# A change to a kernel

A Trainium2 kernel in raw Bass. Each change is traced through the code before it is run; then its result is given, and at the end why.

## The inputs

From the reference program:

~~~python
kernel_name = 'mk_adaln_ffn_d1_seqx_r4_7d5846'
~~~

The reference program's inputs, by name, type and shape:

~~~text
x: float32 [64, 64, 1024]
cond_128: float32 [64, 128]
L0_cond_W0: float32 [128, 128]
L0_cond_b0: float32 [128]
L0_cond_W1: float32 [128, 128]
L0_cond_b1: float32 [128]
L0_cond_W2: float32 [128, 8]
L0_cond_b2: float32 [8]
L0_cond_weight: float32 [8, 64, 64, 1]
L0_cond_bias_k: float32 [8, 64]
L0_ffn_weight: float32 [1024, 1024]
L0_ffn_bias: float32 [1024]
L0_ffn_lora_A: float32 [3, 16, 1024]
L0_ffn_lora_B: float32 [3, 1024, 16]
L0_ffn_lora_start_indices: int32 [4]
~~~

## The kernel

This version passes the check below.

~~~python
from contextlib import ExitStack
import concourse.bass as bass
from concourse import mybir
BATCH = 64
CHAN = 64
HID = 1024
EMB = 128
NMIX = 8
NLORA = 3
RANK = 16
P = 128
NPAIR = P // CHAN
TILES = BATCH // NPAIR
KC = HID // P
HALF = 512
NH = HID // HALF
LR = NLORA * RANK
LOW = 64
SLOTS = 4
GROUP = 2
GROWS = GROUP * P
BANK_KC = HALF // P
NBANK = KC // BANK_KC
REP = P // NMIX
OG = CHAN // REP
COND_PARTS = {"cond": BATCH, "w0": P, "w1": P, "w2": NMIX, "b0": 1, "b1": 1}
DOWN_CHUNK = 1
FIRST_DOWN_CHUNK = 5
def adaln_ffn(nc, x, cond_pack, b2, mixw, bias_k, w_t, ffn_bias, lora_a_t, lora_b_t, starts, out):
    F32 = mybir.dt.float32
    F32R = mybir.dt.float32r
    I32 = mybir.dt.int32
    ALU = mybir.AluOpType
    ACT = mybir.ActivationFunctionType
    AX_X = mybir.AxisListType.X
    agg_b_dram = nc.dram_tensor("agg_b_scratch", [BATCH, CHAN], F32, kind="Internal").ap()
    ctx = ExitStack()
    with ctx:
        def sb(name, shape, dt=F32):
            return ctx.enter_context(nc.sbuf_tensor(name, shape, dt))
        def ps(name, shape):
            return ctx.enter_context(nc.psum_tensor(name, shape, F32))
        def sem(name):
            return ctx.enter_context(nc.semaphore(name))
        w_hi = sb("w_hi", [P, KC, HID], F32R)
        w_lo = sb("w_lo", [P, KC, HID], F32R)
        w_stage = sb("w_stage", [P, SLOTS, HID])
        x_tile = sb("x_tile", [P, SLOTS, HID])
        u_hi = sb("u_hi", [P, SLOTS // GROUP, KC, GROWS], F32R)
        u_lo = sb("u_lo", [P, SLOTS // GROUP, KC, GROWS], F32R)
        u_sum = sb("u_sum", [P, NBANK, BANK_KC, P])
        out_tile = sb("out_tile", [P, 2, HID])
        mix_blk = sb("mix_blk", [P, TILES, P])
        agg_b_all = sb("agg_b_all", [P, BATCH * CHAN])
        a_stage = sb("a_stage", [P, KC, LR])
        a_parts = sb("a_parts", [P, KC, P], F32R)
        b_stage = sb("b_stage", [P, HID])
        b_hi = sb("b_hi", [P, HID], F32R)
        b_lo = sb("b_lo", [P, HID], F32R)
        t_low_a = sb("t_low_a", [LR, GROWS])
        t_sum = sb("t_sum", [LR, GROWS])
        t_masked = sb("t_masked", [LR, GROWS])
        t_parts = sb("t_parts", [P, 2, GROWS], F32R)
        cond_all = sb("cond_all", [P, sum(COND_PARTS.values())])
        cond_part, at = {}, 0
        for name, width in COND_PARTS.items():
            cond_part[name] = cond_all[:, at:at + width]
            at += width
        warm = sb("warm", [P, 1])
        b2_sb = sb("b2_sb", [BATCH, NMIX])
        h1 = sb("h1", [P, BATCH])
        h2 = sb("h2", [P, BATCH])
        logits = sb("logits", [BATCH, NMIX])
        top = sb("top", [BATCH, 1])
        neg_top = sb("neg_top", [BATCH, 1])
        expd = sb("expd", [BATCH, NMIX])
        exp_sum = sb("exp_sum", [BATCH, 1])
        exp_inv = sb("exp_inv", [BATCH, 1])
        att_rep = sb("att_rep", [BATCH, REP, NMIX])
        att_diag = sb("att_diag", [P, REP, BATCH])
        diag = sb("diag", [P, REP])
        ident = sb("ident", [BATCH, BATCH])
        mixw_sb = sb("mixw_sb", [P, OG, 2, CHAN])
        bias_k_sb = sb("bias_k_sb", [NMIX, CHAN])
        agg_b_sb = sb("agg_b_sb", [BATCH, CHAN])
        starts_i = sb("starts_i", [LR, 2], I32)
        starts_f = sb("starts_f", [LR, 2])
        batch_i = sb("batch_i", [LR, BATCH], I32)
        batch_f = sb("batch_f", [LR, BATCH])
        want = sb("want", [LR, 2])
        mask_a = sb("mask_a", [LR, BATCH])
        mask_b = sb("mask_b", [LR, BATCH])
        mask = sb("mask", [LR, BATCH])
        out_ps = [[ps(f"out_ps{i}{h}", [P, HALF]) for h in range(NH)] for i in range(2)]
        mix_ps = [ps(f"mix_ps{h}", [P, BANK_KC, P]) for h in range(NBANK)]
        t_ps = ps("t_ps", [P, GROWS])
        cond_ps = ps("cond_ps", [P, HALF])
        setup_ps = [out_ps[0][0], out_ps[0][1], out_ps[1][0], out_ps[1][1]]
        x_in = [sem(f"x_in{s}") for s in range(SLOTS)]
        w_in = [sem(f"w_in{s}") for s in range(SLOTS)]
        cond_in = sem("cond_in")
        b2_in = sem("b2_in")
        warm_ready = sem("warm_ready")
        warmed = sem("warmed")
        mixw_in = sem("mixw_in")
        bias_k_in = sem("bias_k_in")
        starts_in = sem("starts_in")
        a_in = sem("a_in")
        b_in = sem("b_in")
        consts_begun = sem("consts_begun")
        diag_made = sem("diag_made")
        ident_made = sem("ident_made")
        want_made = sem("want_made")
        b_cleared = sem("b_cleared")
        h1_summed = sem("h1_summed")
        h1_ready = sem("h1_ready")
        h2_summed = sem("h2_summed")
        h2_ready = sem("h2_ready")
        logits_summed = sem("logits_summed")
        logits_ready = sem("logits_ready")
        top_ready = sem("top_ready")
        exp_ready = sem("exp_ready")
        soft = sem("soft")
        att_ready = sem("att_ready")
        att_t_summed = sem("att_t_summed")
        diag_ready = sem("diag_ready")
        agg_b_summed = sem("agg_b_summed")
        agg_b_ready = sem("agg_b_ready")
        agg_b_out = sem("agg_b_out")
        agg_b_in = [sem(f"agg_b_in{n}") for n in range(2)]
        mixw_summed = sem("mixw_summed")
        mixw_used = sem("mixw_used")
        blk_cleared = sem("blk_cleared")
        blk_even = sem("blk_even")
        blk_odd = sem("blk_odd")
        starts_ready = sem("starts_ready")
        mask_parts = sem("mask_parts")
        mask_ready = sem("mask_ready")
        parts_cleared = sem("parts_cleared")
        w_hi_ready = sem("w_hi_ready")
        w_lo_ready = sem("w_lo_ready")
        a_hi_ready = sem("a_hi_ready")
        a_lo_ready = sem("a_lo_ready")
        b_hi_ready = sem("b_hi_ready")
        b_lo_ready = sem("b_lo_ready")
        mix_done = sem("mix_done")
        u_summed = sem("u_summed")
        u_hi_ready = sem("u_hi_ready")
        u_lo_ready = sem("u_lo_ready")
        t_done = sem("t_done")
        t_low_copied = sem("t_low_copied")
        t_summed = sem("t_summed")
        t_masked_ready = sem("t_masked_ready")
        t_hi_ready = sem("t_hi_ready")
        t_lo_ready = sem("t_lo_ready")
        tile_done = sem("tile_done")
        tile_added = sem("tile_added")
        stored = [sem(f"stored{i}") for i in range(2)]
        block = ctx.enter_context(nc.Block())
        def all_steps(engine, step):
            for s in range(SLOTS):
                step(s, s)
            with engine.Fori(1, TILES // SLOTS - 1) as turn:
                for s in range(SLOTS):
                    step(turn * SLOTS + s, s)
            for s in range(SLOTS):
                step(TILES - SLOTS + s, s)
        def is_first(j, count):
            return isinstance(j, int) and j < count
        def has_next(j):
            return not isinstance(j, int) or j + GROUP < TILES
        @block.sync
        def _(sp):
            sp.dma_start(cond_all[:], cond_pack).then_inc(cond_in, 16)
            sp.dma_start(b2_sb[:], b2.to_broadcast([BATCH, NMIX])).then_inc(b2_in, 16)
            sp.dma_start(bias_k_sb[:], bias_k).then_inc(bias_k_in, 16)
            for half in range(2):
                sp.dma_start(mixw_sb[:, :, half, :], mixw).then_inc(mixw_in, 16)
            def load_w(c):
                if c >= SLOTS:
                    sp.wait_ge(w_hi_ready, c - SLOTS + 1)
                    sp.wait_ge(w_lo_ready, c - SLOTS + 1)
                sp.dma_start(w_stage[:, c % SLOTS, :], w_t[c]).then_inc(w_in[c % SLOTS], 16)
            for c in range(SLOTS):
                load_w(c)
            for s in range(GROUP):
                sp.dma_start(x_tile[:, s, :], x[s]).then_inc(x_in[s], 16)
            def spread_agg_b(n, lo, hi):
                sp.dma_start(agg_b_all[:, lo * CHAN:hi * CHAN],
                             agg_b_dram[lo:hi, :].rearrange("(a b) c -> a (b c)", a=1)
                             .to_broadcast([P, (hi - lo) * CHAN])).then_inc(agg_b_in[n], 16)
            sp.wait_ge(agg_b_ready, 1)
            sp.dma_start(agg_b_dram, agg_b_sb[:]).then_inc(agg_b_out, 16)
            sp.wait_ge(agg_b_out, 16)
            spread_agg_b(0, 0, SLOTS * NPAIR)
            for s in range(GROUP, SLOTS):
                sp.dma_start(x_tile[:, s, :], x[s]).then_inc(x_in[s], 16)
            for c in range(SLOTS, KC):
                load_w(c)
            spread_agg_b(1, SLOTS * NPAIR, BATCH)
            def step(j, s):
                sp.wait_ge(tile_added, j + 1)
                sp.dma_start(out[j], out_tile[:, s % 2, :]).then_inc(stored[s % 2], 16)
                if not isinstance(j, int) or j + SLOTS < TILES:
                    sp.dma_start(x_tile[:, s, :], x[j + SLOTS]).then_inc(x_in[s], 16)
            all_steps(sp, step)
            for i in range(2):
                sp.wait_ge(stored[i], 16 * TILES // 2)
        @block.gpsimd
        def _(pool):
            pool.memset(diag[:], 1.0).then_inc(consts_begun, 1)
            pool.wait_ge(consts_begun, 1)
            pool.affine_select(out=diag[:], in_=diag[:], compare_op=ALU.is_ge, fill=0.0, base=0,
                               pattern=[[-NMIX, REP]], channel_multiplier=1).then_inc(consts_begun, 1)
            pool.wait_ge(consts_begun, 2)
            pool.affine_select(out=diag[:], in_=diag[:], compare_op=ALU.is_ge, fill=0.0, base=NMIX - 1,
                               pattern=[[NMIX, REP]], channel_multiplier=-1).then_inc(diag_made, 1)
            pool.memset(ident[:], 0.0).then_inc(consts_begun, 1)
            pool.wait_ge(consts_begun, 3)
            pool.affine_select(out=ident[:], in_=ident[:], compare_op=ALU.not_equal, fill=1.0, base=0,
                               pattern=[[-1, BATCH]], channel_multiplier=1).then_inc(ident_made, 1)
            pool.memset(b_stage[:], 0.0).then_inc(b_cleared, 1)
            pool.dma_start(starts_i[:, 0:1], starts[2:3, :].to_broadcast([LR, 1])).then_inc(starts_in, 16)
            pool.dma_start(starts_i[0:RANK, 1:2], starts[1:2, :].to_broadcast([RANK, 1])).then_inc(starts_in, 16)
            pool.dma_start(starts_i[RANK:LR, 1:2], starts[3:4, :].to_broadcast([LR - RANK, 1])).then_inc(starts_in, 16)
            pool.dma_start(a_stage[:], lora_a_t).then_inc(a_in, 16)
            pool.wait_ge(b_cleared, 1)
            pool.dma_start(b_stage[0:LR, :], lora_b_t).then_inc(b_in, 16)
            pool.dma_start(b_stage[LR:LR + 1, :], ffn_bias).then_inc(b_in, 16)
            pool.dma_start(b_stage[LOW:LOW + LR, :], lora_b_t).then_inc(b_in, 16)
            pool.memset(a_parts[:].bitcast(F32), 0.0).then_inc(parts_cleared, 1)
            pool.wait_ge(parts_cleared, 1)
            pool.memset(t_parts[32:LOW, :, :].bitcast(F32), 1.0).then_inc(parts_cleared, 1)
            pool.wait_ge(parts_cleared, 2)
            pool.memset(t_parts[P - 32:P, :, :].bitcast(F32), 0.0).then_inc(parts_cleared, 1)
            pool.wait_ge(parts_cleared, 3)
            pool.iota(batch_i[:], [[1, BATCH]], 0, 0).then_inc(want_made, 1)
            pool.memset(want[:], 1.0).then_inc(consts_begun, 1)
            pool.wait_ge(consts_begun, 4)
            pool.affine_select(out=want[:, 0:1], in_=want[:, 0:1], compare_op=ALU.is_ge, fill=0.0,
                               base=RANK - 1, pattern=[[0, 1]], channel_multiplier=-1).then_inc(want_made, 1)
            pool.affine_select(out=want[:, 1:2], in_=want[:, 1:2], compare_op=ALU.is_ge, fill=0.0,
                               base=-RANK, pattern=[[0, 1]], channel_multiplier=1).then_inc(consts_begun, 1)
            pool.wait_ge(consts_begun, 5)
            pool.affine_select(out=want[:, 1:2], in_=want[:, 1:2], compare_op=ALU.is_ge, fill=0.0,
                               base=2 * RANK - 1, pattern=[[0, 1]], channel_multiplier=-1).then_inc(want_made, 1)
        @block.scalar
        def _(act):
            act.wait_ge(warm_ready, 1)
            act.activation(warm[:, 0:1], warm[:, 0:1], ACT.Gelu).then_inc(warmed, 1)
            act.wait_ge(h1_summed, 1)
            act.activation(h1[:], cond_ps[:, 0:BATCH], ACT.Gelu, bias=cond_part["b0"]).then_inc(h1_ready, 1)
            act.wait_ge(h2_summed, 1)
            act.activation(h2[:], cond_ps[:, BATCH:2 * BATCH], ACT.Gelu, bias=cond_part["b1"]).then_inc(h2_ready, 1)
            act.wait_ge(warmed, 1)
            act.activation(warm[:, 0:1], warm[:, 0:1], ACT.Exp).then_inc(warmed, 1)
            act.wait_ge(top_ready, 1)
            act.activation(expd[:], logits[:], ACT.Exp, bias=neg_top[:, 0:1],
                           accum_out=exp_sum[:, 0:1]).then_inc(exp_ready, 1)
            act.wait_ge(agg_b_summed, 1)
            act.activation(agg_b_sb[:], cond_ps[0:BATCH, 256:256 + CHAN], ACT.Copy).then_inc(agg_b_ready, 1)
            def w_high(c):
                act.wait_ge(w_in[c % SLOTS], 16 * (c // SLOTS + 1))
                act.activation(w_hi[:, c, :], w_stage[:, c % SLOTS, :], ACT.Copy).then_inc(w_hi_ready, 1)
            def blk_odd_part(n):
                act.wait_ge(mixw_summed, n + 1)
                q, h = n // 2, n % 2
                lo = CHAN + q * REP + h * REP // 2
                act.activation(mix_blk[CHAN:P, :, lo:lo + REP // 2].rearrange("p t o -> p o t"),
                               setup_ps[n % 4][CHAN:P, :].rearrange("p (o t b) -> p o t b", b=2, t=TILES)[:, :, :, 1],
                               ACT.Copy).then_inc(blk_odd, 1)
            act.wait_ge(blk_cleared, 2)
            for n in range(2 * OG):
                blk_odd_part(n)
                if n in (2, 5):
                    w_high(n // 3)
            def u_high(j, s):
                for h in range(NBANK):
                    act.wait_ge(u_summed, NBANK * j + h + 1)
                    act.activation(u_hi[:, s // GROUP, h * BANK_KC:(h + 1) * BANK_KC, (s % GROUP) * P:(s % GROUP + 1) * P],
                                   u_sum[:, h, :, :], ACT.Copy).then_inc(u_hi_ready, 1)
            w_high(2)
            u_high(0, 0)
            w_high(3)
            u_high(1, 1)
            act.wait_ge(parts_cleared, 3)
            act.wait_ge(a_in, 16)
            act.activation(a_parts[:, :, 0:LR], a_stage[:], ACT.Copy).then_inc(a_hi_ready, 1)
            for c in range(SLOTS, KC):
                w_high(c)
            act.wait_ge(b_in, 48)
            act.activation(b_hi[:], b_stage[:], ACT.Copy).then_inc(b_hi_ready, 1)
            def step(j, s):
                if s % GROUP == 0:
                    g = j // GROUP
                    act.wait_ge(t_done, g + 1)
                    act.activation(t_low_a[:], t_ps[LOW:LOW + LR, :], ACT.Copy).then_inc(t_low_copied, 1)
                    act.wait_ge(t_masked_ready, g + 1)
                    act.activation(t_parts[0:LR, s // GROUP, :], t_masked[:], ACT.Copy).then_inc(t_hi_ready, 1)
                if has_next(j):
                    u_high(j + GROUP, (s + GROUP) % SLOTS)
            all_steps(act, step)
        @block.vector
        def _(dve):
            dve.memset(warm[:], 0.0).then_inc(warm_ready, 1)
            dve.memset(mix_blk[0:CHAN, :, CHAN:P], 0.0).then_inc(blk_cleared, 1)
            dve.memset(mix_blk[CHAN:P, :, 0:CHAN], 0.0).then_inc(blk_cleared, 1)
            def w_low(c):
                dve.wait_ge(w_hi_ready, c + 1)
                dve.tensor_tensor(w_lo[:, c, :], w_stage[:, c % SLOTS, :], w_hi[:, c, :].bitcast(F32),
                                  ALU.subtract).then_inc(w_lo_ready, 1)
            dve.wait_ge(logits_summed, 1)
            dve.wait_ge(b2_in, 16)
            dve.tensor_tensor(logits[:], cond_ps[0:BATCH, 128:128 + NMIX], b2_sb[:], ALU.add).then_inc(logits_ready, 1)
            dve.wait_ge(logits_ready, 1)
            dve.reduce_max(top[:], logits[:], AX_X).then_inc(soft, 1)
            dve.wait_ge(soft, 1)
            dve.tensor_scalar(neg_top[:], top[:], -1.0, None, ALU.mult).then_inc(top_ready, 1)
            dve.wait_ge(exp_ready, 1)
            dve.reciprocal(exp_inv[:], exp_sum[:]).then_inc(soft, 1)
            dve.wait_ge(soft, 2)
            dve.tensor_scalar(att_rep[:], expd[:].unsqueeze(1).to_broadcast([BATCH, REP, NMIX]),
                              exp_inv[:, 0:1], None, ALU.mult).then_inc(att_ready, 1)
            dve.wait_ge(att_t_summed, 1)
            dve.wait_ge(diag_made, 1)
            for h in range(2):
                groups = slice(h * REP // 2, (h + 1) * REP // 2)
                dve.tensor_tensor(att_diag[:, groups, :],
                                  cond_ps[:, 192:192 + BATCH].unsqueeze(1).to_broadcast([P, REP // 2, BATCH]),
                                  diag[:, groups].unsqueeze(2).to_broadcast([P, REP // 2, BATCH]),
                                  ALU.mult).then_inc(diag_ready, 1)
            for n in range(2 * OG):
                dve.wait_ge(mixw_summed, n + 1)
                q, h = n // 2, n % 2
                lo = q * REP + h * REP // 2
                dve.tensor_copy(mix_blk[0:CHAN, :, lo:lo + REP // 2].rearrange("p t o -> p o t"),
                                setup_ps[n % 4][0:CHAN, :].rearrange("p (o t b) -> p o t b", b=2, t=TILES)[:, :, :, 0]).then_inc(blk_even, 1)
                if n in (2, 5):
                    w_low(n // 3)
            def u_sums(j, s):
                for h in range(NBANK):
                    dve.wait_ge(mix_done, NBANK * j + h + 1)
                    if not is_first(j, 1):
                        dve.wait_ge(u_lo_ready, NBANK * (j - 1) + h + 1)
                    rows = agg_b_all[:, bass.ts(j, P)].unsqueeze(1).to_broadcast([P, BANK_KC, P])
                    dve.tensor_tensor(u_sum[:, h, :, :], mix_ps[h][:], rows, ALU.add).then_inc(u_summed, 1)
            def u_lows(j, s):
                for h in range(NBANK):
                    dve.wait_ge(u_hi_ready, NBANK * j + h + 1)
                    part = (slice(None), s // GROUP, slice(h * BANK_KC, (h + 1) * BANK_KC),
                            slice((s % GROUP) * P, (s % GROUP + 1) * P))
                    dve.tensor_tensor(u_lo[part], u_sum[:, h, :, :], u_hi[part].bitcast(F32),
                                      ALU.subtract).then_inc(u_lo_ready, 1)
            w_low(2)
            dve.wait_ge(agg_b_in[0], 16)
            u_sums(0, 0)
            u_lows(0, 0)
            w_low(3)
            u_sums(1, 1)
            u_lows(1, 1)
            dve.wait_ge(a_hi_ready, 1)
            dve.tensor_tensor(a_parts[:, :, LOW:LOW + LR], a_stage[:], a_parts[:, :, 0:LR].bitcast(F32),
                              ALU.subtract).then_inc(a_lo_ready, 1)
            for c in range(SLOTS, KC):
                w_low(c)
            dve.wait_ge(want_made, 3)
            dve.wait_ge(starts_in, 48)
            dve.tensor_copy(starts_f[:], starts_i[:]).then_inc(starts_ready, 1)
            dve.tensor_copy(batch_f[:], batch_i[:]).then_inc(starts_ready, 1)
            dve.wait_ge(starts_ready, 2)
            dve.tensor_scalar(mask_a[:], batch_f[:], starts_f[:, 0:1], want[:, 0:1], ALU.is_lt, ALU.is_equal).then_inc(mask_parts, 1)
            dve.tensor_scalar(mask_b[:], batch_f[:], starts_f[:, 1:2], want[:, 1:2], ALU.is_lt, ALU.is_equal).then_inc(mask_parts, 1)
            dve.wait_ge(mask_parts, 2)
            dve.tensor_tensor(mask[:], mask_a[:], mask_b[:], ALU.mult).then_inc(mask_ready, 1)
            dve.wait_ge(b_hi_ready, 1)
            dve.tensor_tensor(b_lo[:], b_stage[:], b_hi[:].bitcast(F32), ALU.subtract).then_inc(b_lo_ready, 1)
            def add_x(j, s):
                dve.wait_ge(tile_done, j + 1)
                if not is_first(j, 2):
                    dve.wait_ge(stored[s % 2], (j // 2) * 16 if isinstance(j, int) else (j - s % 2) * 8)
                for h in range(NH):
                    cols = slice(h * HALF, (h + 1) * HALF)
                    last = dve.tensor_tensor(out_tile[:, s % 2, cols], out_ps[s % 2][h][:], x_tile[:, s, cols], ALU.add)
                last.then_inc(tile_added, 1)
            def step(j, s):
                if not is_first(j, 1):
                    add_x(j - 1, (s - 1) % SLOTS)
                if s % GROUP == 0:
                    g = j // GROUP
                    dve.wait_ge(t_low_copied, g + 1)
                    if not is_first(j, 1):
                        dve.wait_ge(t_masked_ready, g)
                        dve.wait_ge(t_lo_ready, g)
                    dve.tensor_tensor(t_sum[:], t_ps[0:LR, :], t_low_a[:], ALU.add).then_inc(t_summed, 1)
                    dve.wait_ge(t_summed, g + 1)
                    own = mask[:, bass.ts(j // GROUP, GROUP * NPAIR)].unsqueeze(2).to_broadcast([LR, GROUP * NPAIR, CHAN])
                    dve.tensor_tensor(t_masked[:].rearrange("p (b c) -> p b c", c=CHAN),
                                      t_sum[:].rearrange("p (b c) -> p b c", c=CHAN), own,
                                      ALU.mult).then_inc(t_masked_ready, 1)
                    dve.wait_ge(t_hi_ready, g + 1)
                    dve.tensor_tensor(t_parts[LOW:LOW + LR, s // GROUP, :], t_masked[:],
                                      t_parts[0:LR, s // GROUP, :].bitcast(F32), ALU.subtract).then_inc(t_lo_ready, 1)
                if has_next(j):
                    if is_first(j, 3) and j == SLOTS - GROUP:
                        dve.wait_ge(agg_b_in[1], 16)
                    u_sums(j + GROUP, (s + GROUP) % SLOTS)
                    u_lows(j + GROUP, (s + GROUP) % SLOTS)
            all_steps(dve, step)
            add_x(TILES - 1, SLOTS - 1)
        @block.tensor
        def _(pe):
            pe.wait_ge(cond_in, 16)
            pe.matmul(cond_ps[:, 0:BATCH], cond_part["w0"], cond_part["cond"], start=True, stop=True).then_inc(h1_summed, 1)
            pe.wait_ge(h1_ready, 1)
            pe.matmul(cond_ps[:, BATCH:2 * BATCH], cond_part["w1"], h1[:], start=True, stop=True).then_inc(h2_summed, 1)
            pe.wait_ge(h2_ready, 1)
            pe.matmul(cond_ps[0:BATCH, 128:128 + NMIX], h2[:], cond_part["w2"], start=True, stop=True).then_inc(logits_summed, 1)
            pe.wait_ge(ident_made, 1)
            pe.wait_ge(att_ready, 1)
            pe.matmul(cond_ps[:, 192:192 + BATCH], att_rep[:].rearrange("b g k -> b (g k)"), ident[:],
                      start=True, stop=True).then_inc(att_t_summed, 1)
            pe.wait_ge(mixw_in, 32)
            for n in range(2 * OG):
                q, h = n // 2, n % 2
                if n < 2:
                    pe.wait_ge(diag_ready, h + 1)
                if n == 1:
                    pe.wait_ge(bias_k_in, 16)
                    pe.matmul(cond_ps[0:BATCH, 256:256 + CHAN], att_diag[0:NMIX, 0, :], bias_k_sb[:],
                              start=True, stop=True).then_inc(agg_b_summed, 1)
                if n >= 4:
                    pe.wait_ge(blk_even, n - 3)
                    pe.wait_ge(blk_odd, n - 3)
                pe.matmul(setup_ps[n % 4][:], mixw_sb[:, q, :, :].rearrange("p a i -> p (a i)"),
                          att_diag[:, h * REP // 2:(h + 1) * REP // 2, :].rearrange("p g b -> p (g b)"),
                          start=True, stop=True).then_inc(mixw_summed, 1)
            def mix_chunk(j, s, c):
                h, k = c // BANK_KC, c % BANK_KC
                if k == 0:
                    if c == 0:
                        if isinstance(j, int):
                            pe.wait_ge(x_in[s], 16 * (j // SLOTS + 1))
                        else:
                            pe.wait_ge(x_in[s], (j - s + SLOTS) * (16 // SLOTS))
                    if not is_first(j, 1):
                        pe.wait_ge(u_summed, NBANK * (j - 1) + h + 1)
                mm = pe.matmul(mix_ps[h][:, k, :], x_tile[:, s, c * P:(c + 1) * P], mix_blk[:, j, :],
                               start=True, stop=True)
                if k == BANK_KC - 1:
                    mm.then_inc(mix_done, 1)
            pe.wait_ge(blk_even, 2 * OG)
            pe.wait_ge(blk_odd, 2 * OG)
            for j in range(GROUP):
                for c in range(KC):
                    mix_chunk(j, j, c)
            def main_chunk(s, c, first_tile):
                lhs = (slice(None), s // GROUP, c, slice((s % GROUP) * P, (s % GROUP + 1) * P))
                if first_tile:
                    pe.wait_ge(w_hi_ready, c + 1)
                    pe.wait_ge(w_lo_ready, c + 1)
                for u_part, w_part in ((u_hi, w_hi), (u_hi, w_lo), (u_lo, w_hi)):
                    for h in range(NH):
                        pe.matmul(out_ps[s % 2][h][:], u_part[lhs], w_part[:, c, h * HALF:(h + 1) * HALF],
                                  start=(c == 0 and u_part is u_hi and w_part is w_hi), stop=False)
            def lora_down(g, parity):
                if not isinstance(g, int) or g > 0:
                    pe.wait_ge(t_summed, g)
                else:
                    pe.wait_ge(a_hi_ready, 1)
                    pe.wait_ge(a_lo_ready, 1)
                pe.wait_ge(u_lo_ready, NBANK * GROUP * (g + 1))
                for c in range(KC):
                    for u_part in (u_hi, u_lo):
                        mm = pe.matmul(t_ps[:], a_parts[:, c, :], u_part[:, parity, c, :],
                                       start=(c == 0 and u_part is u_hi), stop=(c == KC - 1 and u_part is u_lo))
                mm.then_inc(t_done, 1)
            def lora_up(j, s, first_tile):
                if first_tile:
                    pe.wait_ge(b_hi_ready, 1)
                    pe.wait_ge(b_lo_ready, 1)
                if s % GROUP == 0:
                    pe.wait_ge(t_hi_ready, j // GROUP + 1)
                    pe.wait_ge(t_lo_ready, j // GROUP + 1)
                lhs = t_parts[:, s // GROUP, (s % GROUP) * P:(s % GROUP + 1) * P]
                for part in (b_hi, b_lo):
                    for h in range(NH):
                        mm = pe.matmul(out_ps[s % 2][h][:], lhs, part[:, h * HALF:(h + 1) * HALF],
                                       start=False, stop=part is b_lo)
                mm.then_inc(tile_done, 1)
            def step(j, s):
                first_tile = is_first(j, 1)
                pe.wait_ge(u_lo_ready, NBANK * (j + 1))
                if not is_first(j, 2):
                    pe.wait_ge(tile_added, j - 1)
                for c in range(KC):
                    main_chunk(s, c, first_tile)
                    if c == (FIRST_DOWN_CHUNK if first_tile else DOWN_CHUNK) and s % GROUP == 0:
                        lora_down(j // GROUP, s // GROUP)
                    if c < KC // 2 and has_next(j):
                        for m in range(2):
                            mix_chunk(j + GROUP, (s + GROUP) % SLOTS, 2 * c + m)
                lora_up(j, s, first_tile)
            all_steps(pe, step)
def kernel(**inputs):
    import numpy as np
    import concourse.bacc as bacc
    from concourse.bass_utils import run_bass_kernel_spmd
    def layout(a, shape, axes):
        return np.ascontiguousarray(np.transpose(np.reshape(a, shape), axes))
    i = {name: np.asarray(a) for name, a in inputs.items()}
    arrays = {
        "x": i["x"].reshape(TILES, P, HID),
        "cond_pack": np.concatenate([
            np.transpose(i["cond_128"]), i["L0_cond_W0"], i["L0_cond_W1"], i["L0_cond_W2"],
            i["L0_cond_b0"].reshape(P, 1), i["L0_cond_b1"].reshape(P, 1)], axis=1),
        "b2": i["L0_cond_b2"].reshape(1, NMIX),
        "mixw": layout(i["L0_cond_weight"], (NMIX, OG, REP, CHAN), (2, 0, 1, 3)).reshape(P, OG, CHAN),
        "bias_k": i["L0_cond_bias_k"],
        "w_t": layout(i["L0_ffn_weight"], (HID, KC, P), (1, 2, 0)),
        "ffn_bias": i["L0_ffn_bias"].reshape(1, HID),
        "lora_a_t": layout(i["L0_ffn_lora_A"], (LR, KC, P), (2, 1, 0)),
        "lora_b_t": layout(i["L0_ffn_lora_B"], (NLORA, HID, RANK), (0, 2, 1)).reshape(LR, HID),
        "starts": i["L0_ffn_lora_start_indices"].reshape(NLORA + 1, 1),
    }
    arrays = {name: np.ascontiguousarray(a) for name, a in arrays.items()}
    nc = bacc.Bacc("TRN2", target_bir_lowering=False, num_devices=1)
    args = {name: nc.dram_tensor(f"in_{name}", a.shape, mybir.dt.from_np(a.dtype), kind="ExternalInput").ap()
            for name, a in arrays.items()}
    out = nc.dram_tensor("out", (TILES, P, HID), mybir.dt.float32, kind="ExternalOutput").ap()
    adaln_ffn(nc, out=out, **args)
    r = run_bass_kernel_spmd(nc, [{f"in_{name}": a for name, a in arrays.items()}], core_ids=[0])
    return r.results[0]["out"].reshape(BATCH, CHAN, HID)
~~~

## The check

Each version is built for the chip and then run in the instruction-level simulator with its race detector on. The run must end, and the outputs must be finite and agree with the reference within bounds. A version can fail by a data race, a semaphore race, a deadlock, NaN or inf, wrong values, a read of memory that it has not written, or a refusal by the build. The simulator fills memory that was never written with NaN and refuses most reads of bytes that still belong to an earlier tile. The race detector takes semaphore waits and drains, with what follows from them, as order. Queue order serves between TensorE's matmuls and transposes, except in the row-tile case below; on another engine it does not order a compute instruction's write after an earlier compute instruction's read, whatever the distance. It also counts as data races, when nothing orders them, two engines on one PSUM bank and 32-partition quadrant, reads included; two matmuls from different row tiles of one tiling mode into one bank and quadrant; and two Pool instructions in which different Q7 cores both read or both write the same 16 partitions, the cores being counted from each operand's start partition. A wait on an engine's compute instruction covers its earlier compute instructions. Most reads of SBUF or PSUM bytes last written under another tensor's name are refused, padding included.

## Change 1, to the kernel above

~~~diff
--- before.py
+++ after.py
@@ -22,7 +22,8 @@
 BANK_KC = HALF // P
 NBANK = KC // BANK_KC
 REP = P // NMIX
-OG = CHAN // REP
+OSET = REP // NPAIR
+OG = CHAN // OSET
 COND_PARTS = {"cond": BATCH, "w0": P, "w1": P, "w2": NMIX, "b0": 1, "b1": 1}
 DOWN_CHUNK = 1
 FIRST_DOWN_CHUNK = 5
@@ -77,10 +78,11 @@
         exp_sum = sb("exp_sum", [BATCH, 1])
         exp_inv = sb("exp_inv", [BATCH, 1])
         att_rep = sb("att_rep", [BATCH, REP, NMIX])
-        att_diag = sb("att_diag", [P, REP, BATCH])
+        att_t = sb("att_t", [NMIX, BATCH])
+        att_diag = sb("att_diag", [P, OSET, TILES])
         diag = sb("diag", [P, REP])
         ident = sb("ident", [BATCH, BATCH])
-        mixw_sb = sb("mixw_sb", [P, OG, 2, CHAN])
+        mixw_sb = sb("mixw_sb", [P, OG, NPAIR, CHAN])
         bias_k_sb = sb("bias_k_sb", [NMIX, CHAN])
         agg_b_sb = sb("agg_b_sb", [BATCH, CHAN])
         starts_i = sb("starts_i", [LR, 2], I32)
@@ -102,6 +104,7 @@
         b2_in = sem("b2_in")
         warm_ready = sem("warm_ready")
         warmed = sem("warmed")
+        mixw_cleared = sem("mixw_cleared")
         mixw_in = sem("mixw_in")
         bias_k_in = sem("bias_k_in")
         starts_in = sem("starts_in")
@@ -123,13 +126,13 @@
         soft = sem("soft")
         att_ready = sem("att_ready")
         att_t_summed = sem("att_t_summed")
+        att_t_ready = sem("att_t_ready")
         diag_ready = sem("diag_ready")
         agg_b_summed = sem("agg_b_summed")
         agg_b_ready = sem("agg_b_ready")
         agg_b_out = sem("agg_b_out")
         agg_b_in = [sem(f"agg_b_in{n}") for n in range(2)]
         mixw_summed = sem("mixw_summed")
-        mixw_used = sem("mixw_used")
         blk_cleared = sem("blk_cleared")
         blk_even = sem("blk_even")
         blk_odd = sem("blk_odd")
@@ -174,17 +177,18 @@
             sp.dma_start(cond_all[:], cond_pack).then_inc(cond_in, 16)
             sp.dma_start(b2_sb[:], b2.to_broadcast([BATCH, NMIX])).then_inc(b2_in, 16)
             sp.dma_start(bias_k_sb[:], bias_k).then_inc(bias_k_in, 16)
-            for half in range(2):
-                sp.dma_start(mixw_sb[:, :, half, :], mixw).then_inc(mixw_in, 16)
+            sp.wait_ge(mixw_cleared, 1)
+            for b in range(NPAIR):
+                sp.dma_start(mixw_sb[b * CHAN:(b + 1) * CHAN, :, b, :], mixw).then_inc(mixw_in, 16)
             def load_w(c):
                 if c >= SLOTS:
                     sp.wait_ge(w_hi_ready, c - SLOTS + 1)
                     sp.wait_ge(w_lo_ready, c - SLOTS + 1)
                 sp.dma_start(w_stage[:, c % SLOTS, :], w_t[c]).then_inc(w_in[c % SLOTS], 16)
-            for c in range(SLOTS):
-                load_w(c)
             for s in range(GROUP):
                 sp.dma_start(x_tile[:, s, :], x[s]).then_inc(x_in[s], 16)
+                load_w(s)
+            load_w(2)
             def spread_agg_b(n, lo, hi):
                 sp.dma_start(agg_b_all[:, lo * CHAN:hi * CHAN],
                              agg_b_dram[lo:hi, :].rearrange("(a b) c -> a (b c)", a=1)
@@ -193,9 +197,11 @@
             sp.dma_start(agg_b_dram, agg_b_sb[:]).then_inc(agg_b_out, 16)
             sp.wait_ge(agg_b_out, 16)
             spread_agg_b(0, 0, SLOTS * NPAIR)
+            load_w(3)
             for s in range(GROUP, SLOTS):
                 sp.dma_start(x_tile[:, s, :], x[s]).then_inc(x_in[s], 16)
-            for c in range(SLOTS, KC):
+                load_w(s + GROUP)
+            for c in range(KC - GROUP, KC):
                 load_w(c)
             spread_agg_b(1, SLOTS * NPAIR, BATCH)
             def step(j, s):
@@ -208,6 +214,8 @@
                 sp.wait_ge(stored[i], 16 * TILES // 2)
         @block.gpsimd
         def _(pool):
+            pool.memset(mixw_sb[:], 0.0).then_inc(mixw_cleared, 1)
+            pool.wait_ge(mixw_cleared, 1)
             pool.memset(diag[:], 1.0).then_inc(consts_begun, 1)
             pool.wait_ge(consts_begun, 1)
             pool.affine_select(out=diag[:], in_=diag[:], compare_op=ALU.is_ge, fill=0.0, base=0,
@@ -246,6 +254,9 @@
                                base=2 * RANK - 1, pattern=[[0, 1]], channel_multiplier=-1).then_inc(want_made, 1)
         @block.scalar
         def _(act):
+            def w_high(c):
+                act.wait_ge(w_in[c % SLOTS], 16 * (c // SLOTS + 1))
+                act.activation(w_hi[:, c, :], w_stage[:, c % SLOTS, :], ACT.Copy).then_inc(w_hi_ready, 1)
             act.wait_ge(warm_ready, 1)
             act.activation(warm[:, 0:1], warm[:, 0:1], ACT.Gelu).then_inc(warmed, 1)
             act.wait_ge(h1_summed, 1)
@@ -257,23 +268,22 @@
             act.wait_ge(top_ready, 1)
             act.activation(expd[:], logits[:], ACT.Exp, bias=neg_top[:, 0:1],
                            accum_out=exp_sum[:, 0:1]).then_inc(exp_ready, 1)
+            w_high(0)
+            act.wait_ge(att_t_summed, 1)
+            act.activation(att_t[:], cond_ps[0:NMIX, 192:192 + BATCH], ACT.Copy).then_inc(att_t_ready, 1)
             act.wait_ge(agg_b_summed, 1)
             act.activation(agg_b_sb[:], cond_ps[0:BATCH, 256:256 + CHAN], ACT.Copy).then_inc(agg_b_ready, 1)
-            def w_high(c):
-                act.wait_ge(w_in[c % SLOTS], 16 * (c // SLOTS + 1))
-                act.activation(w_hi[:, c, :], w_stage[:, c % SLOTS, :], ACT.Copy).then_inc(w_hi_ready, 1)
             def blk_odd_part(n):
                 act.wait_ge(mixw_summed, n + 1)
-                q, h = n // 2, n % 2
-                lo = CHAN + q * REP + h * REP // 2
-                act.activation(mix_blk[CHAN:P, :, lo:lo + REP // 2].rearrange("p t o -> p o t"),
-                               setup_ps[n % 4][CHAN:P, :].rearrange("p (o t b) -> p o t b", b=2, t=TILES)[:, :, :, 1],
+                lo = CHAN + n * 2 * OSET
+                act.activation(mix_blk[CHAN:P, :, lo:lo + 2 * OSET].rearrange("p t o -> p o t"),
+                               setup_ps[n][CHAN:P, :].rearrange("p (o t) -> p o t", t=TILES),
                                ACT.Copy).then_inc(blk_odd, 1)
             act.wait_ge(blk_cleared, 2)
-            for n in range(2 * OG):
+            for n in range(OG // 2):
                 blk_odd_part(n)
-                if n in (2, 5):
-                    w_high(n // 3)
+                if n == 1:
+                    w_high(1)
             def u_high(j, s):
                 for h in range(NBANK):
                     act.wait_ge(u_summed, NBANK * j + h + 1)
@@ -323,20 +333,20 @@
                               exp_inv[:, 0:1], None, ALU.mult).then_inc(att_ready, 1)
             dve.wait_ge(att_t_summed, 1)
             dve.wait_ge(diag_made, 1)
-            for h in range(2):
-                groups = slice(h * REP // 2, (h + 1) * REP // 2)
-                dve.tensor_tensor(att_diag[:, groups, :],
-                                  cond_ps[:, 192:192 + BATCH].unsqueeze(1).to_broadcast([P, REP // 2, BATCH]),
-                                  diag[:, groups].unsqueeze(2).to_broadcast([P, REP // 2, BATCH]),
+            for b in range(NPAIR):
+                rows, groups = slice(b * CHAN, (b + 1) * CHAN), slice(b * OSET, (b + 1) * OSET)
+                own = cond_ps[rows, 192:192 + BATCH].rearrange("p (t b) -> p b t", b=NPAIR)[:, b, :]
+                dve.tensor_tensor(att_diag[rows, :, :], own.unsqueeze(1).to_broadcast([CHAN, OSET, TILES]),
+                                  diag[rows, groups].unsqueeze(2).to_broadcast([CHAN, OSET, TILES]),
                                   ALU.mult).then_inc(diag_ready, 1)
-            for n in range(2 * OG):
+            w_low(0)
+            for n in range(OG // 2):
                 dve.wait_ge(mixw_summed, n + 1)
-                q, h = n // 2, n % 2
-                lo = q * REP + h * REP // 2
-                dve.tensor_copy(mix_blk[0:CHAN, :, lo:lo + REP // 2].rearrange("p t o -> p o t"),
-                                setup_ps[n % 4][0:CHAN, :].rearrange("p (o t b) -> p o t b", b=2, t=TILES)[:, :, :, 0]).then_inc(blk_even, 1)
-                if n in (2, 5):
-                    w_low(n // 3)
+                lo = n * 2 * OSET
+                dve.tensor_copy(mix_blk[0:CHAN, :, lo:lo + 2 * OSET].rearrange("p t o -> p o t"),
+                                setup_ps[n][0:CHAN, :].rearrange("p (o t) -> p o t", t=TILES)).then_inc(blk_even, 1)
+                if n == 2:
+                    w_low(1)
             def u_sums(j, s):
                 for h in range(NBANK):
                     dve.wait_ge(mix_done, NBANK * j + h + 1)
@@ -419,21 +429,19 @@
             pe.wait_ge(att_ready, 1)
             pe.matmul(cond_ps[:, 192:192 + BATCH], att_rep[:].rearrange("b g k -> b (g k)"), ident[:],
                       start=True, stop=True).then_inc(att_t_summed, 1)
-            pe.wait_ge(mixw_in, 32)
-            for n in range(2 * OG):
-                q, h = n // 2, n % 2
-                if n < 2:
-                    pe.wait_ge(diag_ready, h + 1)
-                if n == 1:
+            pe.wait_ge(mixw_in, 16 * NPAIR)
+            pe.wait_ge(diag_ready, NPAIR)
+            for q in range(OG):
+                cols = slice(q % 2 * OSET * TILES, (q % 2 + 1) * OSET * TILES)
+                mm = pe.matmul(setup_ps[q // 2][:, cols], mixw_sb[:, q, :, :].rearrange("p b i -> p (b i)"),
+                               att_diag[:].rearrange("p o t -> p (o t)"), start=True, stop=True)
+                if q % 2 == 1:
+                    mm.then_inc(mixw_summed, 1)
+                if q == 1:
                     pe.wait_ge(bias_k_in, 16)
-                    pe.matmul(cond_ps[0:BATCH, 256:256 + CHAN], att_diag[0:NMIX, 0, :], bias_k_sb[:],
+                    pe.wait_ge(att_t_ready, 1)
+                    pe.matmul(cond_ps[0:BATCH, 256:256 + CHAN], att_t[:], bias_k_sb[:],
                               start=True, stop=True).then_inc(agg_b_summed, 1)
-                if n >= 4:
-                    pe.wait_ge(blk_even, n - 3)
-                    pe.wait_ge(blk_odd, n - 3)
-                pe.matmul(setup_ps[n % 4][:], mixw_sb[:, q, :, :].rearrange("p a i -> p (a i)"),
-                          att_diag[:, h * REP // 2:(h + 1) * REP // 2, :].rearrange("p g b -> p (g b)"),
-                          start=True, stop=True).then_inc(mixw_summed, 1)
             def mix_chunk(j, s, c):
                 h, k = c // BANK_KC, c % BANK_KC
                 if k == 0:
@@ -448,8 +456,8 @@
                                start=True, stop=True)
                 if k == BANK_KC - 1:
                     mm.then_inc(mix_done, 1)
-            pe.wait_ge(blk_even, 2 * OG)
-            pe.wait_ge(blk_odd, 2 * OG)
+            pe.wait_ge(blk_even, OG // 2)
+            pe.wait_ge(blk_odd, OG // 2)
             for j in range(GROUP):
                 for c in range(KC):
                     mix_chunk(j, j, c)
@@ -514,7 +522,7 @@
             np.transpose(i["cond_128"]), i["L0_cond_W0"], i["L0_cond_W1"], i["L0_cond_W2"],
             i["L0_cond_b0"].reshape(P, 1), i["L0_cond_b1"].reshape(P, 1)], axis=1),
         "b2": i["L0_cond_b2"].reshape(1, NMIX),
-        "mixw": layout(i["L0_cond_weight"], (NMIX, OG, REP, CHAN), (2, 0, 1, 3)).reshape(P, OG, CHAN),
+        "mixw": layout(i["L0_cond_weight"], (NMIX, OG, OSET, CHAN), (2, 0, 1, 3)).reshape(OSET * NMIX, OG, CHAN),
         "bias_k": i["L0_cond_bias_k"],
         "w_t": layout(i["L0_ffn_weight"], (HID, KC, P), (1, 2, 0)),
         "ffn_bias": i["L0_ffn_bias"].reshape(1, HID),
~~~

### Trace

1. Hunks in order.
- Constants: OSET = 16 // 2 = 8; OG = 8 (was 4).
- SBUF: new `att_t` [8,64]; `att_diag` [128,8,32]; `mixw_sb` [128,8,2,64].
- Semaphores: new `mixw_cleared`, `att_t_ready`; `mixw_used` dropped.
- SP: waits `mixw_cleared`, loads `mixw` into one partition half per b; `load_w` and x loads reordered.
- Pool: memset of `mixw_sb` comes first.
- ACT: `w_high(0)` moves early; new copy `cond_ps[0:NMIX, 192:256]` to `att_t`; four `blk_odd_part` calls; `w_high(1)` at n == 1.
- DVE: `att_diag` built per partition half from `cond_ps[rows, 192:256]`; `w_low(0)`; four `blk_even` copies; `w_low(1)` at n == 2.
- PE: eight setup matmuls, two per bank; `agg_b` matmul uses `att_t`; waits become `OG // 2`.
- Host: `mixw` has shape (64, 8, 64).

2. `mixw_sb`. Is the memset ordered before the DMAs? `pool.memset(mixw_sb[:], 0.0).then_inc(mixw_cleared, 1)` is met by `sp.wait_ge(mixw_cleared, 1)`. The destinations `[0:64, :, 0, :]` and `[64:128, :, 1, :]` have shape [64,8,64], like `mixw`. PE waits `mixw_in >= 32`, the full count of both DMAs, and the zeros come before them. All bytes are written under this name. Closed.

3. The `att_t` copy and its neighbours on `cond_ps`. `cond_ps` is [128, 512] fp32, which is 2 KiB per partition, one bank.
- Writer: `pe.matmul(cond_ps[:, 192:192 + BATCH], ...).then_inc(att_t_summed, 1)`.
- ACT reader: `act.wait_ge(att_t_summed, 1)`, then `act.activation(att_t[:], cond_ps[0:NMIX, 192:192 + BATCH], ACT.Copy)`. Partitions 0 to 7, quadrant 0.
- DVE reader: `dve.wait_ge(att_t_summed, 1)`, `dve.wait_ge(diag_made, 1)`, then at b = 0 `own = cond_ps[rows, 192:256]` with rows 0:64, quadrants 0 and 1. At b = 1 rows are 64:128, quadrants 2 and 3, which the ACT copy does not touch.

Does anything order the ACT copy against the b = 0 `tensor_tensor`?

ACT before DVE: the DVE waits ahead of b = 0 are `logits_summed`, `b2_in`, `logits_ready`, `soft`, `exp_ready`, `att_t_summed` and `diag_made`. The latest ACT instruction they cover is the Exp that raises `exp_ready`, which precedes the copy. `att_t_ready` is waited on only by PE, at q == 1, which comes after `pe.wait_ge(diag_ready, NPAIR)` and feeds nothing back to this DVE instruction. `w_low(0)` waits `w_hi_ready >= 1`, but it stands after the loop and covers `w_high(0)`, which precedes the copy.

DVE before ACT: the ACT waits ahead of the copy are `top_ready`, `w_in[0] >= 16` inside `w_high(0)`, and `att_t_summed`. Through PE, `att_t_summed` follows `att_ready`, the DVE instruction before the loop. `w_in[0]` comes from an SP DMA behind `mixw_cleared` only. `diag_ready` is never waited on by ACT.

Both engines are released by the same increment and neither waits for the other. The Trainium skill, PSUM — Partial Sum Buffer, states that two engines on one bank and quadrant collide, a ScalarE read against a VectorE read included. The check counts this pairing as a data race. The missing order does not depend on how long `w_in[0]` delays ACT. Finding: an unordered ACT read and DVE read on the `cond_ps` bank, quadrant 0.

In the passing version, ACT's next access to `cond_ps` after h2 waits on `agg_b_summed`, which followed `diag_ready >= 2`, so the pair is new.

4. The `agg_b` matmul writes `cond_ps[0:64, 256:320]`. It comes after `pe.wait_ge(diag_ready, 2)` and `pe.wait_ge(att_t_ready, 1)`, so both readers have finished. `att_t` is fully written by the copy. lhsT [8,64] against `bias_k_sb` [8,64] gives [64,64], both starting at partition 0. ACT reads the result behind `agg_b_summed`. No fault here.

5. Setup matmuls. q = 0 writes `setup_ps[0][:, 0:256]`, q = 1 `setup_ps[0][:, 256:512]` and increments `mixw_summed` to 1. q = 4 writes `setup_ps[2][:, 0:256]`. q = 7 writes `setup_ps[3][:, 256:512]`, count 4. Each has `start=True, stop=True`, so the second one in a bank clears bits and leaves the data. No bank is reused, so the removed waits `blk_even`/`blk_odd >= n - 3` guarded a reuse that no longer exists. DVE reads quadrants 0 and 1 and ACT reads quadrants 2 and 3 of bank n, behind `mixw_summed >= n + 1`, while PE has moved to bank n + 1. `main_chunk` writes `out_ps` only after the waits for 4 on both semaphores, and each reaches 4. Safe.

6. Values. Partition p = 64b + 8o + k. `cond_ps[p, 192 + batch]` holds att[batch, p % 8]. `diag[p, g]` is 1 where g = p // 8 = 8b + o, so `diag[rows, groups]` selects o' = o. `own` takes batch 2t + b. `mixw[8o + k, q, i]` is W[k, 8q + o, i]. The output at partition (b, i), column (o', t) is the sum over k of W[k, 8q + o', i] · att[2t + b, k], with the zeros blocking the other b. Bank n holds 16 channels from 16n, in [o, t] order, copied to `lo = 16n`: 0, 16, 32, 48 covers 0:64, and adding CHAN covers 64:128. The indices agree. Operands at b = 1: output, PSUM input and `diag` all start at partition 64, with one PSUM input, which is legal.

7. SP order. The sequence is x0, w0, x1, w1, w2, then the wait on `agg_b_ready`, the spread, w3, x2, `load_w(4)`, x3, `load_w(5)`, `load_w(6)`, `load_w(7)`. All eight chunks load once, in slots 0 to 3 twice, matching `16 * (c // SLOTS + 1)`.
Can it hang?
- `agg_b_ready` needs ACT past `w_high(0)`, and w0 is issued before SP's wait.
- `agg_b_summed` needs `att_t_ready` and `diag_ready`, neither behind SP's wait.
- `load_w(4)` needs `w_lo_ready >= 1`, from `w_low(0)`. `load_w(5)` needs 2, from n == 2 on DVE after n == 1 on ACT.
- `load_w(7)` needs `w_low(3)`, which needs `w_high(3)`, w3, `agg_b_in[0]` and x0, all issued earlier.

The `w_high` order 0, 1, 2, 3, 4 to 7 and the matching `w_low` order keep the counts aligned with chunks. No cycle.

8. Space shrinks overall: `att_diag` drops 3 KiB, `att_t` adds 256 bytes, and `mixw_sb` goes from 2 KiB to 4 KiB. The Pool memset is waited on before the next Pool instruction and touches only its own tensor.

9. Weighing. Shapes, values, counts and the SP reorder all close. One fault remains: the ACT copy into `att_t` and the DVE `tensor_tensor` at b = 0 both read quadrant 0 of the `cond_ps` bank with no semaphore path in either direction. It lies in the setup phase and holds on every schedule. The run is expected to stop on a data race, a PSUM bank conflict.

Verdict before the run: it fails with a data race (chance of passing: 4 in 100).

### Result

The version failed with a data race.

~~~text
PsumBankConflict: PSUM bank conflict (core 0): Activation READ(cond_ps) and the earlier DVE READ(cond_ps) both use PSUM bank 7, partitions 0-31, and nothing orders them: the earlier instruction is DVE instruction #9 and engine Activation is only synchronized with DVE instructions through #8.
Prior Instruction I-393 : DVE TensorTensor wait:S[diag_made]>=1 out=[dt.float32@att_diag_set:[[256, 64], [1, 256]]] in=[dt.float32@cond_ps_set+192:[[512, 64], [0, 8], [2, 32]], dt.float32@diag_set:[[16, 64], [1, 8], [0, 32]]] op=AluOpType.mult  update:S[diag_ready]++1
Current Instruction I-223 : ACT Activation wait:S[att_t_summed]>=1 out=[dt.float32@att_t_set:[[64, 8], [1, 64]]] in=[dt.float32@cond_ps_set+192:[[512, 8], [1, 64]], 0, 1, 0] func=ActivationFunctionType.Copy  update:S[att_t_ready]++1
~~~

## Trying a fix

Step 3 found this fault. DVE instruction #9 is the b = 0 `tensor_tensor`, ACT's I-223 is the copy into `att_t`, and both read bank 7, partitions 0-31. ACT's knowledge of DVE ends at #8. ACT has to wait for the first `diag_ready` increment before the copy.

~~~diff
--- before.py
+++ after.py
@@ -271,4 +271,5 @@
             w_high(0)
             act.wait_ge(att_t_summed, 1)
+            act.wait_ge(diag_ready, 1)
             act.activation(att_t[:], cond_ps[0:NMIX, 192:192 + BATCH], ACT.Copy).then_inc(att_t_ready, 1)
             act.wait_ge(agg_b_summed, 1)
~~~

The first `diag_ready` increment is raised by the b = 0 instruction, so the copy follows it. The b = 1 read stays on partitions 64 to 127, apart from the copy's quadrant. No cycle arises: neither DVE instruction waits for `att_t_ready`. The second increment follows the counted one, so the count is safe. The remaining risk is a fault that the first message hid; steps 4 to 8 found none. Chance of passing: 93 in 100.

The patched version passed the check.

The run confirms that the added wait removes the reported conflict and that no other fault stood behind it in the simulator; the patched version was not run on a chip. The patch cures the fault with one wait. It gives up the overlap of the `att_t` copy with the b = 0 `tensor_tensor`, and the kept wait on `att_t_summed` is now implied.

## Why change 1 failed

The rule comes from the Trainium skill, PSUM — Partial Sum Buffer: two engines must not use one bank and quadrant at once, even when both only read. Before the change there was no such copy, and ACT's read of `cond_ps[0:BATCH, 256:256 + CHAN]` waited on `agg_b_summed`, behind `diag_ready` at 2.

A chip would be harmed too whenever the two reads overlap in time: that page reports status 1004 and wrong data for colliding readers (not run on a chip here).

The trace in hindsight. Step 3 decided it, and what it says of the two readers and of the missing order holds. Its list of the ACT waits ahead of the copy is incomplete: it leaves out `warm_ready`, `h1_summed`, `h2_summed` and `warmed`, which come earlier and reach no DVE instruction past #8. The trace named no second fault. The patched version differs from the failing one in one wait only, so in the simulator its pass agrees with the index mapping of step 6, the dropped `n - 3` waits of step 5 and the reordered loads of step 7, though no run tested those hunks alone.

To carry over. When a change adds or moves an access to a PSUM tile, list every other engine's access to that bank and 32-partition quadrant, reads included. A shared wait on the producing matmul does not order two readers; where they share a bank and quadrant, one must be ordered behind the other's completion, directly or through other waits.
